# Expert-row prefetch distance in the routed-expert loop: load schedule and slot-reuse waits on the activation queue

A Trainium2 kernel in raw Bass, reviewed for correctness before it was run.

## The reference

~~~python
import numpy as np
import jax
import jax.numpy as jnp
def _softmax(x, axis=-1):
    return jax.nn.softmax(x, axis=axis)
def _gelu(x):
    return jax.nn.gelu(x, approximate=True)
def _silu(x):
    return jax.nn.silu(x)
def _sigmoid(x):
    return jax.nn.sigmoid(x)
def _layernorm(x, axis=-1, eps=1e-05):
    m = jnp.mean(x, axis=axis, keepdims=True)
    v = jnp.var(x, axis=axis, keepdims=True)
    return (x - m) / jnp.sqrt(v + eps)
def _scatter_add(tgt, idx, src, axis=0):
    return tgt.at[idx].add(src)
def _segment_sum(src, seg, n):
    return jax.ops.segment_sum(src, seg, n)
kernel_name = 'mk_seq_preln_d1_jaxref_r8_71c02e'
def setup_inputs(seed: int=0):
    np.random.seed(seed)
    _w = jnp.asarray
    def _L0_attn_setup():
        import jax, jax.numpy as jnp
        import numpy as np
        N_HEADS = 16
        N_KV_HEADS = 4
        MAX_TIMESCALE = 10000.0
        def rms_norm(x):
            var = jnp.mean(jnp.square(x.astype(jnp.float32)), axis=-1, keepdims=True)
            return (x * jax.lax.rsqrt(var + 1e-06)).astype(x.dtype)
        def rotate_half(x):
            x1, x2 = jnp.split(x, 2, axis=-1)
            return jnp.concatenate([-x2, x1], axis=-1)
        def sine_table(features, length):
            fraction = jnp.arange(0, features, 2, dtype=jnp.float32) / features
            inv_freq = 1.0 / MAX_TIMESCALE ** fraction
            sinusoid = jnp.arange(length, dtype=jnp.float32)[:, None] * inv_freq[None, :]
            sinusoid = jnp.concatenate([sinusoid, sinusoid], axis=-1)
            return (jnp.sin(sinusoid), jnp.cos(sinusoid))
        key = jax.random.key(seed)
        ks = jax.random.split(key, 5)
        B, T, C = (2, 128, 256)
        N, K = (N_HEADS, N_KV_HEADS)
        H = C // N
        init_std = np.sqrt(2.0 / (5.0 * C))
        wang_std = 2.0 / 24 / np.sqrt(N * H)
        x = jax.random.normal(ks[0], (B, T, C), dtype=jnp.float32)
        q_kernel = jax.random.normal(ks[1], (C, N * H), dtype=jnp.float32) * init_std
        k_kernel = jax.random.normal(ks[2], (C, K * H), dtype=jnp.float32) * init_std
        v_kernel = jax.random.normal(ks[3], (C, K * H), dtype=jnp.float32) * init_std
        out_kernel = jax.random.normal(ks[4], (N * H, C), dtype=jnp.float32) * wang_std
        return {'x': x, 'q_kernel': q_kernel, 'k_kernel': k_kernel, 'v_kernel': v_kernel, 'out_kernel': out_kernel}
    _L0_attn_in = _L0_attn_setup()
    def _L0_ffn_setup():
        import jax, jax.numpy as jnp
        import numpy as np
        TOP_K = 4
        key = jax.random.key(seed)
        ks = jax.random.split(key, 8)
        B, S, H = (1, 128, 256)
        E, I = (60, 176)
        I_SH = 704
        s = 0.02
        return {'hidden_states': jax.random.normal(ks[0], (B, S, H), jnp.float32), 'gate_w': jax.random.normal(ks[1], (E, H), jnp.float32) * s, 'shared_gate_w': jax.random.normal(ks[2], (1, H), jnp.float32) * s, 'w13': jax.random.normal(ks[3], (E, 2 * I, H), jnp.float32) * s, 'w2': jax.random.normal(ks[4], (E, H, I), jnp.float32) * s, 'se_gate_up_w': jax.random.normal(ks[5], (2 * I_SH, H), jnp.float32) * s, 'se_down_w': jax.random.normal(ks[6], (H, I_SH), jnp.float32) * s}
    _L0_ffn_in = _L0_ffn_setup()
    _d = {'L0_attn_x': _L0_attn_in['x'], 'L0_attn_q_kernel': _L0_attn_in['q_kernel'], 'L0_attn_k_kernel': _L0_attn_in['k_kernel'], 'L0_attn_v_kernel': _L0_attn_in['v_kernel'], 'L0_attn_out_kernel': _L0_attn_in['out_kernel'], 'L0_ffn_gate_w': _L0_ffn_in['gate_w'], 'L0_ffn_shared_gate_w': _L0_ffn_in['shared_gate_w'], 'L0_ffn_w13': _L0_ffn_in['w13'], 'L0_ffn_w2': _L0_ffn_in['w2'], 'L0_ffn_se_gate_up_w': _L0_ffn_in['se_gate_up_w'], 'L0_ffn_se_down_w': _L0_ffn_in['se_down_w']}
    _x0 = _d['L0_attn_x']
    _d['L0_attn_x'] = jax.random.normal(jax.random.fold_in(jax.random.key(seed), 1), (2, 1024, 256), dtype=_x0.dtype)
    del _x0
    return _d
def reference(L0_attn_x, L0_attn_q_kernel, L0_attn_k_kernel, L0_attn_v_kernel, L0_attn_out_kernel, L0_ffn_gate_w, L0_ffn_shared_gate_w, L0_ffn_w13, L0_ffn_w2, L0_ffn_se_gate_up_w, L0_ffn_se_down_w):
    def _L0_attn_ref(x, q_kernel, k_kernel, v_kernel, out_kernel):
        import jax, jax.numpy as jnp
        import numpy as np
        N_HEADS = 16
        N_KV_HEADS = 4
        MAX_TIMESCALE = 10000.0
        def rms_norm(x):
            var = jnp.mean(jnp.square(x.astype(jnp.float32)), axis=-1, keepdims=True)
            return (x * jax.lax.rsqrt(var + 1e-06)).astype(x.dtype)
        def rotate_half(x):
            x1, x2 = jnp.split(x, 2, axis=-1)
            return jnp.concatenate([-x2, x1], axis=-1)
        def sine_table(features, length):
            fraction = jnp.arange(0, features, 2, dtype=jnp.float32) / features
            inv_freq = 1.0 / MAX_TIMESCALE ** fraction
            sinusoid = jnp.arange(length, dtype=jnp.float32)[:, None] * inv_freq[None, :]
            sinusoid = jnp.concatenate([sinusoid, sinusoid], axis=-1)
            return (jnp.sin(sinusoid), jnp.cos(sinusoid))
        B, T, C = x.shape
        N, K = (N_HEADS, N_KV_HEADS)
        G = N // K
        H = C // N
        q = rms_norm(jnp.dot(x, q_kernel))
        k = rms_norm(jnp.dot(x, k_kernel))
        v = jnp.dot(x, v_kernel)
        q = q.reshape(B, T, K, G, H)
        k = k.reshape(B, T, K, H)
        v = v.reshape(B, T, K, H)
        sin, cos = sine_table(H, T)
        qcos = cos[None, :, None, None, :]
        qsin = sin[None, :, None, None, :]
        kcos = cos[None, :, None, :]
        ksin = sin[None, :, None, :]
        q = (q * qcos + rotate_half(q) * qsin).astype(x.dtype)
        k = (k * kcos + rotate_half(k) * ksin).astype(x.dtype)
        scale = jax.lax.rsqrt(jnp.array(H, dtype=jnp.float32)).astype(q.dtype)
        logits = jnp.einsum('btkgh,bskh->bkgts', q * scale, k)
        probs = jax.nn.softmax(logits.astype(jnp.float32), axis=-1).astype(logits.dtype)
        encoded = jnp.einsum('bkgts,bskh->btkgh', probs, v)
        encoded = encoded.reshape(B, T, N * H)
        return jnp.dot(encoded, out_kernel)
    def _L0_ffn_ref(hidden_states, gate_w, shared_gate_w, w13, w2, se_gate_up_w, se_down_w):
        import jax, jax.numpy as jnp
        import numpy as np
        TOP_K = 4
        orig_shape = hidden_states.shape
        E, H = gate_w.shape
        I = w2.shape[2]
        x = hidden_states.reshape(-1, H)
        M = x.shape[0]
        gu = x @ se_gate_up_w.T
        I_sh = se_down_w.shape[1]
        shared = jax.nn.silu(gu[:, :I_sh]) * gu[:, I_sh:] @ se_down_w.T
        shared = shared * jax.nn.sigmoid(x @ shared_gate_w.T)
        logits = x @ gate_w.T
        probs = jax.nn.softmax(logits.astype(jnp.float32), axis=-1)
        weights, sel = jax.lax.top_k(probs, TOP_K)
        cw = jnp.zeros((M, E), jnp.float32).at[jnp.arange(M)[:, None], sel].add(weights)
        def step(acc, ews):
            w13_e, w2_e, cw_e = ews
            gu_e = x @ w13_e.T
            h = jax.nn.silu(gu_e[:, :I]) * gu_e[:, I:]
            return (acc + cw_e[:, None] * (h @ w2_e.T), None)
        sparse, _ = jax.lax.scan(step, jnp.zeros((M, H), jnp.float32), (w13, w2, cw.T))
        return (shared + sparse).reshape(orig_shape)
    x = L0_attn_x
    x = x + _L0_attn_ref(_layernorm(x, axis=-1), L0_attn_q_kernel, L0_attn_k_kernel, L0_attn_v_kernel, L0_attn_out_kernel)
    x = x + _L0_ffn_ref(_layernorm(x, axis=-1), L0_ffn_gate_w, L0_ffn_shared_gate_w, L0_ffn_w13, L0_ffn_w2, L0_ffn_se_gate_up_w, L0_ffn_se_down_w)
    return x
_drawn_inputs = setup_inputs
def setup_inputs(seed=0):
    import zlib
    import numpy as np
    out = dict(_drawn_inputs(seed))
    spreads = {}
    factors = {'L0_attn_q_kernel': 8.0,
     'L0_attn_k_kernel': 8.0,
     'L0_attn_v_kernel': 8.0,
     'L0_attn_out_kernel': 8.0,
     'L0_ffn_gate_w': 8.0,
     'L0_ffn_shared_gate_w': 8.0,
     'L0_ffn_w13': 8.0,
     'L0_ffn_w2': 8.0,
     'L0_ffn_se_gate_up_w': 3.997,
     'L0_ffn_se_down_w': 4.004}
    for name, (base, spread) in spreads.items():
        noise = np.random.default_rng([zlib.crc32(name.encode()), seed]).standard_normal(out[name].shape)
        drawn = base * np.exp(spread * noise) if base else spread * noise
        out[name] = jnp.asarray(drawn.astype(out[name].dtype))
    for name, factor in factors.items():
        out[name] = (out[name] * factor).astype(out[name].dtype)
    return out
~~~

## The kernel before

This version passed the check below.

Parts that the change does not touch are left out, as marked.

~~~python
import concourse.bass as bass
from concourse import mybir
from contextlib import ExitStack
def attention_moe_block(nc, x_in, wq_in, wk_in, wv_in, wo_in, gate_in, w13_in, w2_in,
                        sup_in, sdown_in, cos_in, sin_in, out):
    fp32 = mybir.dt.float32
    f32r = mybir.dt.float32r
    i32 = mybir.dt.int32
    u32 = mybir.dt.uint32
    ALU = mybir.AluOpType
    ACT = mybir.ActivationFunctionType
    X_AXIS = mybir.AxisListType.X
    P = 128
    TOK, C = x_in.shape
    KC = C // P
    NB = 2
    T = TOK // NB
    NT = TOK // P
    TB = T // P
    HD = 16
    NKV = wk_in.shape[1] // HD
    NH = wq_in.shape[1] // HD
    G = NH // NKV
    QC = 512
    NQC = T // QC
    TQ = QC // P
    KVC = NKV * HD
    QK = C + KVC
    NPAIR = NH // 2
    SLOTS = 4
    E = gate_in.shape[1] - 1
    TOPK = 4
    F2 = w13_in.shape[2] // KC
    F = F2 // 2
    FH = F // 2
    W13 = KC * F2
    WE = W13 + 2 * C
    NTILE = (TOK * TOPK + (P - 1) * E) // P
    RING = 8
    RELAY = 3
    ROW = C + 1 + 2 * TOPK
    R_ID, R_W, R_E = C, C + 1, C + 1 + TOPK
    NACC = 2
    NXS = 8
    FS = sup_in.shape[1] // 2
    NFS = (FS + P - 1) // P
    HALVES = 2 * NKV * (T // P)
    STEPS = HALVES // 2
    NSB, NPB, LAG = 3, 6, 2
    def dram(name, shape, dt):
        return nc.dram_tensor(name, shape, dt, kind="Internal").ap()
    sorted_rows = dram("sorted_rows", (NTILE * P, ROW), fp32)
    acc = [dram(f"token_sum{a}", (TOK + P, C), fp32) for a in range(NACC)]
    x_tiles = x_in.rearrange("(t p) c -> p t c", p=P)
    out_tiles = out.rearrange("(t p) c -> p t c", p=P)
    ctx = ExitStack()
    with ctx:
        def keep(name, shape, dt=fp32):
            return ctx.enter_context(nc.sbuf_tensor(name, shape, dt))
        def sem(name):
            return ctx.enter_context(nc.semaphore(name))
        def sb(scope, name, shape, dt=fp32):
            return scope.enter_context(nc.sbuf_tensor(name, shape, dt))
        def ps(scope, name, cols):
            return scope.enter_context(nc.psum_tensor(name, [P, cols], fp32))
        xres = keep("xres", [P, NT, C])
        ident = keep("ident", [P, P])
        tri = keep("tri", [P, P])
        ones = keep("ones", [P, P])
        iota_e = keep("iota_e", [P, E])
        eps = keep("eps", [P, 2])
        init_row = keep("init_row", [P, ROW])
        token_id = keep("token_id", [P, NT], i32)
        iota_i = keep("iota_i", [P, E], i32)
        gw = keep("gw", [P, KC, E + 1])
        macc = keep("macc", [P, 2, E])
        lg = keep("lg", [P, NT, E + 1])
        top = keep("top", [P, NT, TOPK])
        chosen = keep("chosen", [P, NT, TOPK])
        rank = keep("rank", [P, NT, TOPK])
        rows = keep("rows", [P, NT, ROW])
        x2T = keep("x2T", [P, KC, TOK])
        sa = ExitStack()
        cos = sb(sa, "cos", [P, TB, HD])
        sin = sb(sa, "sin", [P, TB, HD])
        wqkv = sb(sa, "wqkv", [P, KC, C + 2 * KVC])
        wo = sb(sa, "wo", [P, KC, C])
        var = sb(sa, "var", [P, TB * 2])
        newton = sb(sa, "newton", [P, TB * 2])
        qst = sb(sa, "qst", [P, NPAIR, T], f32r)
        kst = sb(sa, "kst", [P, 2, NKV, T], f32r)
        vext = sb(sa, "vext", [P, TB, NKV, 32])
        sa1 = ExitStack()
        st = sb(sa1, "st", [P, TB, 6])
        mv = sb(sa1, "mv", [P, TB, 2])
        rstd = sb(sa1, "rstd", [P, TB])
        xn = sb(sa1, "xn", [P, TB, C])
        xnT = sb(sa1, "xnT", [P, 2, C])
        sq_junk = sb(sa1, "sq_junk", [P, QK])
        msq = sb(sa1, "msq", [P, TB, 2])
        rinv = sb(sa1, "rinv", [P, TB, 2])
        raw = sb(sa1, "raw", [P, TB, QK])
        rc_t = sb(sa1, "rc_t", [P, QK])
        rs_t = sb(sa1, "rs_t", [P, QK])
        qkr = sb(sa1, "qkr", [P, 2, QK])
        qsplit = sb(sa1, "qsplit", [P, 2, NH, SLOTS, HD], f32r)
        ksplit = sb(sa1, "ksplit", [P, 2, NKV, 2 * SLOTS, HD], f32r)
        sa1.close()
        sa2 = ExitStack()
        probs = sb(sa2, "probs", [P, NPB, 2 * QC])
        enr = sb(sa2, "enr", [P, 2, QC])
        rsum = sb(sa2, "rsum", [P, 2, TQ, G])
        enc = sb(sa2, "enc", [P, NQC, TQ, C])
        encT = sb(sa2, "encT", [P, 2, 2 * C])
        st2 = sb(sa2, "st2", [P, TQ, 6])
        mv2 = sb(sa2, "mv2", [P, TQ, 2])
        xn2 = sb(sa2, "xn2", [P, TQ, C])
        xt2 = sb(sa2, "xt2", [P, 2, 2 * C])
        lg_now = sb(sa2, "lg_now", [P, TQ, E])
        top_now = sb(sa2, "top_now", [P, TQ, 8])
        topi_now = sb(sa2, "topi_now", [P, TQ, 8], u32)
        e_now = sb(sa2, "e_now", [P, TQ * TOPK])
        hot = sb(sa2, "hot", [P, TQ, TOPK, E])
        mask = sb(sa2, "mask", [P, TQ, E])
        mask_sum = sb(sa2, "mask_sum", [P, E])
        hr = sb(sa2, "hr", [P, TQ, TOPK, E])
        sa2.close()
        sa.close()
        sm = ExitStack()
        sup = sb(sm, "sup", [P, KC, 2 * FS])
        sdown = sb(sm, "sdown", [P, NFS, C])
        ring = sb(sm, "ring", [P, RING * WE])
        hot_base = sb(sm, "hot_base", [P, 2, TOPK, E])
        ex = sb(sm, "ex", [P, NT, E + 1])
        den = sb(sm, "den", [P, NT, 2])
        top4 = sb(sm, "top4", [P, NT, TOPK])
        sgate = sb(sm, "sgate", [P, NT])
        cnt = sb(sm, "cnt", [P, 8, E])
        cnt_i = sb(sm, "cnt_i", [P, 3, E], i32)
        tile_row = sb(sm, "tile_row", [P, 1])
        eid = sb(sm, "eid", [P, 2])
        eid_b = sb(sm, "eid_b", [P, P])
        expert_of = sb(sm, "expert_of", [P, NTILE])
        expert_i = sb(sm, "expert_i", [1, NTILE], i32)
        slot_f = sb(sm, "slot_f", [P, NT, TOPK])
        slot = sb(sm, "slot", [P, NT * TOPK], i32)
        sg = sb(sm, "sg", [P, 2, QC])
        shT = sb(sm, "shT", [P, NFS, QC])
        xs = sb(sm, "xs", [P, NXS, ROW])
        xsT = sb(sm, "xsT", [P, 2, C])
        hg = sb(sm, "hg", [P, 2, F])
        hh = sb(sm, "hh", [P, 2, F])
        hT = sb(sm, "hT", [FH, 2, 2 * P])
        cw4 = sb(sm, "cw4", [P, 8, TOPK])
        cw = sb(sm, "cw", [P, 8])
        ys = sb(sm, "ys", [P, 4, C])
        fin = sb(sm, "fin", [P, NACC, 2, TQ, C])
        sm.close()
        sp1 = ExitStack()
        p_xT = [ps(sp1, f"p_xT{i}", 512) for i in range(2)]
        p_qkv = [ps(sp1, f"p_qkv{i}", 512) for i in range(2)]
        p_st = [ps(sp1, f"p_st{i}", 4 * P) for i in range(3)]
        sp1.close()
        sp2 = ExitStack()
        p_s = [ps(sp2, f"p_s{i}", 2 * QC) for i in range(NSB)]
        p_o = ps(sp2, "p_o", QC)
        bench = ps(sp2, "bench", QC)
        sp2.close()
        sp5 = ExitStack()
        p_g = [ps(sp5, f"p_g{i}", QC) for i in range(2)]
        p_u = [ps(sp5, f"p_u{i}", QC) for i in range(2)]
        p_d = [ps(sp5, f"p_d{i}", 512) for i in range(2)]
        p_tot = ps(sp5, "p_tot", 512)
        p_eid = ps(sp5, "p_eid", 512)
        sp5.close()
# ... lines 176 to 254 left out
        y_ready = sem("y_ready")
        y_added = [sem(f"y_added{a}") for a in range(NACC)]
        acc_loaded = [sem(f"acc_loaded{c}") for c in range(NT // TQ)]
        acc_summed = sem("acc_summed")
        out_ready = sem("out_ready")
        out_stored = sem("out_stored")
        ROUNDS = NQC * NKV
        USTEPS = NQC * STEPS
# ... lines 263 to 270 left out
        NJOB = sum(map(len, jobs.values())) + len(last_jobs)
# ... lines 272 to 274 left out
        ENGINES = 4
# ... lines 276 to 285 left out
        def _(sp):
# ... lines 287 to 296 left out
            sp.dma_start(sorted_rows.rearrange("(t p) c -> p t c", p=P),
                         init_row[:, :].unsqueeze(1).to_broadcast([P, NTILE, ROW])).then_inc(sorted_init, 16)
            for a in range(NACC):
                sp.dma_start(acc[a].rearrange("(t p) c -> p t c", p=P),
                             init_row[:, 0:C].unsqueeze(1).to_broadcast([P, TOK // P + 1, C])).then_inc(sorted_init, 16)
# ... lines 302 to 320 left out
            def refill(e, s):
                free_at = sp.value_load(cnt_i[0:1, 2, bass.ds(e - RING, 1)], min_val=1, max_val=NTILE + 1)
                sp.wait_ge(tiles_done, free_at)
                load_expert(e, s)
# ... lines 325 to 328 left out
            NR = (E - RING) // RING
# ... lines 330 to 336 left out
            for e in range(E - RELAY, E):
                relay(e, e % RING)
            nacc = [(NTILE - a + NACC - 1) // NACC for a in range(NACC)]
            for a in range(NACC):
                sp.wait_ge(y_added[a], 16 * nacc[a])
            for c in range(NT // TQ):
                if c >= 2:
                    sp.wait_ge(acc_summed, c - 1)
                for a in range(NACC):
                    sp.dma_start(fin[:, a, c % 2, :, :],
                                 acc[a][c * QC:(c + 1) * QC, :].rearrange("(t p) c -> p t c", p=P))\
# ... lines 348 to 356 left out
        def _(pool):
# ... lines 358 to 372 left out
            g.iota(iota_i[:, :], [[1, E]], base=0, channel_multiplier=0).then_inc(const_step, 1)
            pool.wait_ge(const_step, 2)
            g.memset(kst[64:128, 0, :, :].bitcast(fp32), 0.0).then_inc(const_step, 1)
            pool.wait_ge(const_step, 3)
            g.memset(kst[0:64, 1, :, :].bitcast(fp32), 0.0).then_inc(const_step, 1)
            pool.wait_ge(const_step, 4)
            g.tensor_copy(iota_e[:, :], iota_i[:, :])
            g.tensor_copy(rows[:, :, R_ID].bitcast(i32), token_id[:, :])
            g.affine_select(out=ident[:, :], in_=ident[:, :], compare_op=ALU.not_equal, fill=1.0, base=0,
                            pattern=[[-1, P]], channel_multiplier=1)
            g.affine_select(out=tri[:, :], in_=tri[:, :], compare_op=ALU.is_gt, fill=0.0, base=0,
                            pattern=[[1, P]], channel_multiplier=-1).then_inc(consts_ready, 1)
            with pool.Fori(0, NB, 1) as b:
                for i in range(TB):
                    n = b * TB + i + 1
                    if i >= 2:
                        pool.wait_ge(stack_in_psum, 3 * (n - 2))
                    wait_apart(pool, roped, n)
                    k_src = qkr[:, i % 2, C:QK].rearrange("p (h o d) -> p h o d", o=1, d=HD)\
                        .to_broadcast([P, NKV, SLOTS, HD])
                    high = ksplit[:, i % 2, :, 0:2 * SLOTS:2, :]
                    low = ksplit[:, i % 2, :, 1:2 * SLOTS:2, :]
                    nc.gpsimd.tensor_copy(high, k_src).then_inc(k_high, 1)
                    pool.wait_ge(k_high, n)
                    nc.gpsimd.tensor_tensor(low, k_src, high.bitcast(fp32), ALU.subtract).then_inc(k_split, 1)
                stage_end(pool, b * 2 + 1)
                for qc in range(NQC):
                    tile = b * TB + qc * TQ
                    wait_apart(pool, xn2_ready, tile + TQ)
                    nc.gpsimd.tensor_copy(rows[:, bass.ds(tile, TQ), 0:C], xn2[:, :, :]).then_inc(rows_copied, 1)
                    wait_apart(pool, xt2_ready, 2 * (2 * b + qc) + 2)
                    nc.gpsimd.tensor_copy(x2T[:, :, bass.ds(tile * P, QC)].rearrange("p k (q t) -> p q k t", t=P),
                                          xt2[:, :, :].rearrange("p h (q k t) -> p (h q) k t", q=2, k=KC))\
                        .then_inc(x2T_copied, 1)
                stage_end(pool, b * 2 + 2)
            pool.wait_ge(sorted_init, 16 * (1 + NACC))
            for t in range(NT):
                if t % TQ == 0:
                    pool.wait_ge(slots_ready, t // TQ + 1)
                for k in range(TOPK):
                    pool.indirect_dma_start(
                        sorted_rows, bass.IndirectOffsetOnAxis(ap=slot[:, t * TOPK + k:t * TOPK + k + 1], axis=0),
                        rows[:, t, :], None).then_inc(scattered, 16)
            stage_end(pool, 2 * NB + 1)
            def add_tile(i, d, reuse):
                a = d % NACC
                wait_apart(pool, y_ready, i + 1)
                if reuse:
                    wait_apart(pool, y_added[a], before(i, d) * 16)
                pool.indirect_dma_start(
                    acc[a], bass.IndirectOffsetOnAxis(ap=xs[:, d % NXS, R_ID:R_ID + 1].bitcast(i32), axis=0),
                    ys[:, d % 4, :], None, compute_op=ALU.add).then_inc(y_added[a], 16)
            def before(i, d):
                return (i - d) // NACC + d // NACC if isinstance(i, int) else half_base + d // NACC
            NG = NTILE // NXS
            for i in range(NXS):
                add_tile(i, i, i >= NACC)
            with pool.Fori(1, NG, 1) as g:
                half_base = g * (NXS // NACC)
                for d in range(NXS):
                    add_tile(g * NXS + d, d, True)
            for i in range(NG * NXS, NTILE):
                add_tile(i, i % NXS, True)
        @block.scalar
        def _(act):
            def copy(o, i_, **kw):
                return nc.scalar.activation(o, i_, ACT.Copy, **kw)
            def project_out(b, i):
                act.wait_ge(qkv_in_psum, b * TB + i + 1)
                pq = p_qkv[i % 2]
                nc.scalar.activation(sq_junk[:, 0:C], pq[:, 0:C], ACT.Square, scale=float(C) ** -0.5,
                                     accum_out=msq[:, i, 0:1]).then_inc(squares, 1)
                nc.scalar.activation(sq_junk[:, C:QK], pq[:, C:QK], ACT.Square, scale=float(KVC) ** -0.5,
                                     accum_out=msq[:, i, 1:2]).then_inc(squares, 1)
                copy(vext[:, i, :, 0:HD], pq[:, QK:QK + KVC].rearrange("p (h d) -> p h d", d=HD))
                copy(raw[:, i, :], pq[:, 0:QK]).then_inc(raw_ready, 1)
                act.wait_ge(squares, 2 * (b * TB + i) + 2)
            act.wait_ge(consts_ready, 1)
            with act.Fori(0, NB, 1) as b:
                for i in range(TB):
                    n = b * TB + i + 1
                    act.wait_ge(xT_in_psum, n)
                    if i >= 2:
                        act.wait_ge(qkv_in_psum, n - 2)
                    copy(xnT[:, i % 2, :], p_xT[i % 2][:, 0:C]).then_inc(xT_ready, 1)
                    if i >= 1:
                        project_out(b, i - 1)
                project_out(b, TB - 1)
                for i in range(TB):
                    for part in range(3):
                        act.wait_ge(stack_in_psum, b * 3 * TB + 3 * i + part + 1)
                        pst = p_st[part][:, :].rearrange("p (h t) -> p h t", t=P)
                        cols = slice(i * P, (i + 1) * P)
                        if part < 2:
                            last = copy(qst[:, 4 * part:4 * part + 4, cols], pst)
                        else:
                            copy(kst[0:64, 0, :, cols], pst[0:64])
                            last = copy(kst[64:128, 1, :, cols], pst[64:128])
                        last.then_inc(stack_ready, 1)
                stage_end(act, b * 2 + 1)
                for j in range(2 * USTEPS):
                    act.wait_ge(scores_ready, b * 2 * USTEPS + j + 1)
                    if j >= NPB:
                        act.wait_ge(probs_used, b * USTEPS + (j - NPB) // 2 + 1)
                    nc.scalar.activation(probs[:, j % NPB, :], p_s[j % NSB][:, :], ACT.Exp,
                                         scale=float(HD) ** -0.5).then_inc(probs_ready, 1)
                stage_end(act, b * 2 + 2)
            def shared_silu(c, f):
                n = c * NFS + f + 1
                pf = min(P, FS - f * P)
                act.wait_ge(sgu_in_psum, n)
                if f >= 2:
                    act.wait_ge(sh_ready, n - 2)
                nc.scalar.activation(sg[0:pf, f % 2, :], p_g[f % 2][0:pf, :], ACT.Silu).then_inc(ssilu_ready, 1)
            act.wait_ge(exp_in, 1)
            nc.scalar.activation(ex[:, :, :], ex[:, :, :], ACT.Exp)
            nc.scalar.activation(top4[:, :, :], top4[:, :, :], ACT.Exp).then_inc(exp_out, 1)
            for f in range(NFS):
                shared_silu(0, f)
            act.wait_ge(sh_ready, NFS)
            with act.Fori(1, NT // TQ, 1) as c:
                for f in range(NFS):
                    shared_silu(c, f)
                act.wait_ge(sh_ready, c * NFS + NFS)
            stage_end(act, 2 * NB + 1)
            def load_tile(i, d):
                act.dma_start(xs[:, d % NXS, :], sorted_rows[bass.ds(i * P, P), :]).then_inc(xs_loaded[d % 4], 16)
            def tile(i, d, ahead, reuse_xs, first, scatter_free):
                act.wait_ge(gu_in_psum, i + 1)
                if reuse_xs:
                    act.wait_ge(y_added[d % NACC], scatter_free)
                if ahead:
                    load_tile(i + 4, (d + 4) % NXS)
                if not first:
                    act.wait_ge(h_ready, i - 1)
                nc.scalar.activation(hg[:, d % 2, :], p_gu[d % 2][:, 0:F], ACT.Silu).then_inc(silu_ready, 1)
                if not (first and d == 0):
                    turn(i - 1, d - 1, first)
                if not first:
                    weigh(i - 2, d - 2)
            def turn(i, d, first):
                act.wait_ge(hT_in_psum, i + 1)
                if not first:
                    act.wait_ge(tiles_done, i - 1)
                copy(hT[:, d % 2, :], p_hT[d % 2][0:FH, 0:2 * P]).then_inc(hT_ready, 1)
            def weigh(i, d, reuse=True):
                act.wait_ge(tiles_done, i + 1)
                act.wait_ge(cw_ready, i + 1)
                copy(ys[:, d % 4, :], p_y[d % 2][:, 0:C], scale=cw[:, d % 8:d % 8 + 1]).then_inc(y_ready, 1)
            act.wait_ge(scattered, 16 * NT * TOPK)
            for i in range(4):
                load_tile(i, i)
            for i in range(NXS):
                tile(i, i, True, i >= 4, i < 2, ((i - 4) // NACC + 1) * 16)
            NG = NTILE // NXS
            with act.Fori(1, NG - 1, 1) as g:
                for d in range(NXS):
                    tile(g * NXS + d, d, True, True, False, (g * (NXS // NACC) + (d - 4) // NACC + 1) * 16)
            for i in range((NG - 1) * NXS, NTILE):
                tile(i, i % NXS, i + 4 < NTILE, True, False, ((i - 4) // NACC + 1) * 16)
            turn(NTILE - 1, (NTILE - 1) % NXS, False)
            weigh(NTILE - 2, (NTILE - 2) % NXS)
            weigh(NTILE - 1, (NTILE - 1) % NXS)
        @block.vector
        def _(dve):
            v = nc.vector
            dve.wait_ge(consts_ready, 1)
            dve.wait_ge(x_loaded, 32)
            dve.wait_ge(small_loaded, 16 * 7)
            def rsqrt(value, y, t, eps_, step):
                step(v.tensor_scalar(value, value, eps_, None, ALU.add))
                step(v.tensor_single_scalar(y.bitcast(i32), value.bitcast(i32), 1, ALU.logical_shift_right))
                step(v.tensor_scalar(y.bitcast(i32), y.bitcast(i32), -1.0, float(0x5f3759df), ALU.mult, ALU.add))
                for _ in range(3):
                    step(v.tensor_tensor(t, y, y, ALU.mult))
                    step(v.scalar_tensor_tensor(out=t, in0=t, scalar=-0.5, in1=value, op0=ALU.mult, op1=ALU.mult))
                    step(v.scalar_tensor_tensor(out=y, in0=t, scalar=1.5, in1=y, op0=ALU.add, op1=ALU.mult))
            RSQRT_STEPS = 12 + 1
            with dve.Fori(0, NB, 1) as b:
                done = [0]
                def step(ins):
                    done[0] += 1
                    ins.then_inc(newton_step, 1)
                    dve.wait_ge(newton_step, b * (5 * RSQRT_STEPS) + done[0])
                for i in range(TB):
                    last = v.bn_stats(st[:, i, :], xres[:, bass.ds(b * TB + i, 1), :].rearrange("p a c -> p (a c)"))
                last.then_inc(stats1, 1)
                wait_apart(dve, stats1, 2 * b + 1)
                for i in range(TB):
                    last = v.bn_aggr(mv[:, i, :], st[:, i, :])
                last.then_inc(stats1, 1)
                dve.wait_ge(stats1, 2 * b + 2)
                step(v.tensor_copy(var[:, 0:TB], mv[:, :, 1]))
                rsqrt(var[:, 0:TB], rstd[:, :], newton[:, 0:TB], 1e-5, step)
                for i in range(TB):
                    v.tensor_scalar(xn[:, i, :], xres[:, bass.ds(b * TB + i, 1), :].rearrange("p a c -> p (a c)"),
                                    mv[:, i, 0:1], rstd[:, i:i + 1], ALU.subtract, ALU.mult).then_inc(xn_ready, 1)
                for i in range(TB):
                    n = b * TB + i + 1
                    d = i % 2
                    if i % 4 == 0:
                        dve.wait_ge(raw_ready, n + 3)
                        dve.wait_ge(squares, 2 * (n + 3))
                        four = rinv[:, i:i + 4, :].rearrange("p t k -> p (t k)")
                        step(v.tensor_copy(var[:, 0:8], msq[:, i:i + 4, :].rearrange("p t k -> p (t k)")))
                        rsqrt(var[:, 0:8], four, newton[:, 0:8], 1e-6, step)
                    for lo, hi, k in ((0, C, 0), (C, QK, 1)):
                        heads = (hi - lo) // HD
                        def parts(ap, lo=lo, hi=hi):
                            return ap[:, lo:hi].rearrange("p (h two e) -> p h two e", two=2, e=HD // 2)
                        x_src = parts(raw[:, i, :])
                        v.scalar_tensor_tensor(out=rc_t[:, lo:hi].rearrange("p (h e) -> p h e", e=HD),
                                               in0=raw[:, i, lo:hi].rearrange("p (h e) -> p h e", e=HD),
                                               scalar=rinv[:, i, k:k + 1],
                                               in1=cos[:, i, :].unsqueeze(1).to_broadcast([P, heads, HD]),
                                               op0=ALU.mult, op1=ALU.mult)
                        for h in range(2):
                            last = v.scalar_tensor_tensor(
                                out=parts(rs_t)[:, :, h, :], in0=x_src[:, :, 1 - h, :], scalar=rinv[:, i, k:k + 1],
                                in1=sin[:, i, h * HD // 2:(h + 1) * HD // 2].unsqueeze(1)
                                .to_broadcast([P, heads, HD // 2]), op0=ALU.mult, op1=ALU.mult)
                    last.then_inc(rope_parts, 1)
                    dve.wait_ge(rope_parts, n)
                    if i >= 2:
                        dve.wait_ge(k_split, n - 2)
                    v.tensor_tensor(qkr[:, d, :], rc_t[:, :], rs_t[:, :], ALU.add).then_inc(roped, 1)
                    dve.wait_ge(roped, n)
                    if i >= 2:
                        dve.wait_ge(stack_in_psum, 3 * (n - 2))
                    q_src = qkr[:, d, 0:C].rearrange("p (h o e) -> p h o e", o=1, e=HD)\
                        .to_broadcast([P, NH, 2, HD])
                    high = qsplit[:, d, :, 0:2, :]
                    v.tensor_copy(high, q_src).then_inc(q_high, 1)
                    dve.wait_ge(q_high, n)
                    v.tensor_tensor(qsplit[:, d, :, 2:4, :], q_src, high.bitcast(fp32), ALU.subtract)\
                        .then_inc(q_split, 1)
                stage_end(dve, b * 2 + 1)
                job = [0]
                def on_bench(kind, qc, h):
                    bank = bank_of(job[0])
                    job[0] += 1
                    n = b * NJOB + job[0]
                    if kind == "turn":
                        dve.wait_ge(probs_used, b * USTEPS + (qc + 1) * TB)
                        v.tensor_copy(enr[:, qc % 2, :], p_o[:, :]).then_inc(heads_copied, 1)
                        dve.wait_ge(bench_filled, n)
                        turned = bench[:, :].rearrange("p (t g e) -> p t g e", g=G, e=32)
                        v.reciprocal(rsum[:, qc % 2, :, :], turned[:, :, :, HD]).then_inc(rsum_ready, 1)
                        dve.wait_ge(rsum_ready, b * ROUNDS + qc + 1)
                        r = qc % NKV
                        v.tensor_tensor(enc[:, qc // NKV, :, r * G * HD:(r + 1) * G * HD]
                                        .rearrange("p t (g e) -> p t g e", e=HD), turned[:, :, :, 0:HD],
                                        rsum[:, qc % 2, :, :].unsqueeze(3).to_broadcast([P, TQ, G, HD]),
                                        ALU.mult).then_inc(bench_read, 1)
                        return
                    chunk = 2 * b + qc
                    tile = chunk * TQ
                    four = bass.ds(tile, TQ)
                    if kind == "x2T" and h == 0:
                        wait_apart(dve, bench_read, n - 1)
                        for q in range(TQ):
                            last = v.bn_stats(st2[:, q, :], xres[:, bass.ds(tile + q, 1), :]
                                              .rearrange("p a c -> p (a c)"))
                        last.then_inc(stats2, 1)
                        wait_apart(dve, stats2, 2 * chunk + 1)
                        for q in range(TQ):
                            last = v.bn_aggr(mv2[:, q, :], st2[:, q, :])
                        last.then_inc(stats2, 1)
                        dve.wait_ge(stats2, 2 * chunk + 2)
                        step(v.tensor_copy(var[:, 0:TQ], mv2[:, :, 1]))
                        rsqrt(var[:, 0:TQ], newton[:, TB:TB + TQ], newton[:, 0:TQ], 1e-5, step)
                        if qc:
                            dve.wait_ge(rows_copied, chunk)
                        for q in range(TQ):
                            v.tensor_scalar(xn2[:, q, :], xres[:, bass.ds(tile + q, 1), :]
                                            .rearrange("p a c -> p (a c)"), mv2[:, q, 0:1],
                                            newton[:, TB + q:TB + q + 1], ALU.subtract, ALU.mult)\
                                .then_inc(xn2_ready, 1)
                    dve.wait_ge(bench_filled, n)
                    if kind == "encT":
                        v.tensor_copy(encT[:, h, :], bank[:, :]).then_inc(bench_read, 1)
                    elif kind == "proj":
                        xt = xres[:, bass.ds(tile + 2 * h, 2), :]
                        v.tensor_tensor(xt, xt, bank[:, :].rearrange("p (q c) -> p q c", c=C), ALU.add)\
                            .then_inc(bench_read, 1)
                    elif kind == "x2T":
                        if qc and h == 0:
                            dve.wait_ge(x2T_copied, chunk)
                        v.tensor_copy(xt2[:, h, :], bank[:, :]).then_inc(bench_read, 1)
                        dve.wait_ge(bench_read, n)
# ... lines 663 to 783 left out
            dve.wait_ge(eid_in_psum, 1)
            step(v.tensor_copy(expert_of[:, :], p_eid[:, 0:NTILE]))
            v.tensor_copy(expert_i[:, :], expert_of[0:1, :]).then_inc(tables_ready, 1)
            shared_sums(0)
# ... lines 788 to 797 left out
            def tile_h(i, d, first, last_one, early):
# ... lines 799 to 807 left out
                v.tensor_tensor(hh[:, d % 2, :], hg[:, d % 2, :], p_gu[d % 2][:, F:F2], ALU.mult)\
                    .then_inc(h_ready, 1)
            evacuate(0, 0, True)
            for i in range(NXS):
                tile_h(i, i, i < 1, False, i < 2)
            NG = NTILE // NXS
            with dve.Fori(1, NG, 1) as g:
                for d in range(NXS):
                    tile_h(g * NXS + d, d, False, False, False)
            for i in range(NG * NXS, NTILE):
                tile_h(i, i % NXS, False, i == NTILE - 1, False)
            for c in range(NT // TQ):
                xr = xres[:, c * TQ:(c + 1) * TQ, :]
                dve.wait_ge(acc_loaded[c], 16 * NACC)
                v.tensor_tensor(fin[:, 0, c % 2, :, :], fin[:, 0, c % 2, :, :], fin[:, 1, c % 2, :, :], ALU.add)\
                    .then_inc(acc_summed, 1)
# ... lines 824 to 826 left out
        def _(pe):
# ... lines 828 to 840 left out
            with pe.Fori(0, NB, 1) as b:
# ... lines 842 to 869 left out
                def scores(j):
# ... lines 871 to 873 left out
                    for g in range(2):
                        last = mm(p_s[j % NSB][:, g * QC:(g + 1) * QC], kst[:, g, r, kb * P:(kb + 1) * P],
                                  qst[:, 2 * r + half, qc * QC:(qc + 1) * QC], start=True, stop=True)
                    last.then_inc(scores_ready, 1)
                def values(u):
# ... lines 879 to 888 left out
                def on_bench(kind, qc, h):
# ... lines 890 to 922 left out
                    else:
                        for t in range(TQ):
                            at = t * E
                            mm(bank[:, at:at + E], ones[:, :], macc[:, qc, :], start=True, stop=False)
                            for t_before in range(t):
                                mm(bank[:, at:at + E], ones[:, :], mask[:, t_before, :], start=False, stop=False)
                            last = mm(bank[:, at:at + E], tri[:, :], mask[:, t, :], start=False, stop=True)
                    last.then_inc(bench_filled, 1)
                for u in range(USTEPS + LAG + 2):
# ... lines 932 to 941 left out
                stage_end(pe, b * 2 + 2)
            mm(p_tot[:, 0:E], ones[:, :], macc[:, 0, :], start=True, stop=True).then_inc(totals_in_psum, 1)
            pe.wait_ge(shared_loaded, 48)
            def shared_gate_up(c, f):
# ... lines 946 to 968 left out
            pe.wait_ge(eid_ready, 1)
            mm(p_eid[:, 0:NTILE], eid_b[:, :], ident[:, 0:NTILE], start=True, stop=True).then_inc(eid_in_psum, 1)
            shared_down(0)
            with pe.Fori(1, NT // TQ, 1) as c:
# ... lines 973 to 1001 left out
            def down(i, d, first):
# ... lines 1003 to 1010 left out
                last.then_inc(tiles_done, 1)
            turn_rows(0, 0, 16, True)
            def steady(i, d, group):
                turn_rows(i + 1, d + 1, group, False)
                gate_up(i, d, False)
                turn_h(i - 1, d - 1, False)
                down(i - 2, d - 2, False)
            for i in range(NXS):
                turn_rows(i + 1, i + 1, ((i + 1) // 4 + 1) * 16, i + 1 < 2)
# ... lines 1020 to 1024 left out
            NG = NTILE // NXS
            with pe.Fori(1, NG, 1) as g:
                for d in range(NXS):
                    steady(g * NXS + d, d, (g * (NXS // 4) + (d + 1) // 4 + 1) * 16)
            for i in range(NG * NXS, NTILE + 2):
                if i + 1 < NTILE:
                    turn_rows(i + 1, (i + 1) % NXS, ((i + 1) // 4 + 1) * 16, False)
                if i < NTILE:
                    gate_up(i, i % NXS, False)
                if i - 1 < NTILE:
                    turn_h(i - 1, (i - 1) % NXS, False)
                down(i - 2, (i - 2) % NXS, False)
def _layout(inputs):
    import numpy as np
    a = {k.replace("L0_", ""): np.asarray(v) for k, v in inputs.items()}
    C, P = 256, 128
    E, F2, _ = a["ffn_w13"].shape
    F = a["ffn_w2"].shape[2]
# ... lines 1043 to 1045 left out
    HD, T = 16, a["attn_x"].shape[1]
# ... lines 1047 to 1055 left out
_NAMES = ["x", "wq", "wk", "wv", "wo", "gate", "w13", "w2", "sup", "sdown", "cos", "sin"]
def kernel(**inputs):
# ... lines 1058 to 1060 left out
    from concourse.bass_utils import run_bass_kernel_spmd as _run
    nc = _bacc.Bacc("TRN2", target_bir_lowering=False, num_devices=1)
    arrays, args = {}, []
    for name, a in zip(_NAMES, _layout(inputs)):
        a = _np.ascontiguousarray(a)
        arrays[f"in_{name}_dram"] = a
        args.append(nc.dram_tensor(f"in_{name}_dram", a.shape, _mybir.dt.from_np(a.dtype), kind="ExternalInput").ap())
    shape = inputs["L0_attn_x"].shape
    out = nc.dram_tensor("out_0_dram", (shape[0] * shape[1], shape[2]), _mybir.dt.from_np(_np.dtype("float32")),
# ... lines 1070 to 1074 left out
~~~

## The change

The change names the prefetch distance for sorted expert rows and lowers it from four tiles to three. At step i the scalar queue now loads tile i+3 into the eight-slot `xs` ring. It first waits for the scatter-add of the slot's previous owner, tile i-5, which is one tile older than before. The aim is a slacker reuse wait, so the scalar engine stalls less on the accumulating DMAs while rows still arrive ahead of TensorE.

~~~diff
--- before.py
+++ after.py
@@ -41,8 +41,9 @@
     ROW = C + 1 + 2 * TOPK
     R_ID, R_W, R_E = C, C + 1, C + 1 + TOPK
     NACC = 2
     NXS = 8
+    AHEAD = 3
     FS = sup_in.shape[1] // 2
     NFS = (FS + P - 1) // P
     HALVES = 2 * NKV * (T // P)
     STEPS = HALVES // 2
@@ -499,11 +500,11 @@
                 act.dma_start(xs[:, d % NXS, :], sorted_rows[bass.ds(i * P, P), :]).then_inc(xs_loaded[d % 4], 16)
             def tile(i, d, ahead, reuse_xs, first, scatter_free):
                 act.wait_ge(gu_in_psum, i + 1)
                 if reuse_xs:
-                    act.wait_ge(y_added[d % NACC], scatter_free)
+                    act.wait_ge(y_added[(d + AHEAD) % NACC], scatter_free)
                 if ahead:
-                    load_tile(i + 4, (d + 4) % NXS)
+                    load_tile(i + AHEAD, (d + AHEAD) % NXS)
                 if not first:
                     act.wait_ge(h_ready, i - 1)
                 nc.scalar.activation(hg[:, d % 2, :], p_gu[d % 2][:, 0:F], ACT.Silu).then_inc(silu_ready, 1)
                 if not (first and d == 0):
@@ -519,18 +520,18 @@
                 act.wait_ge(tiles_done, i + 1)
                 act.wait_ge(cw_ready, i + 1)
                 copy(ys[:, d % 4, :], p_y[d % 2][:, 0:C], scale=cw[:, d % 8:d % 8 + 1]).then_inc(y_ready, 1)
             act.wait_ge(scattered, 16 * NT * TOPK)
-            for i in range(4):
+            for i in range(AHEAD):
                 load_tile(i, i)
             for i in range(NXS):
-                tile(i, i, True, i >= 4, i < 2, ((i - 4) // NACC + 1) * 16)
+                tile(i, i, True, i + AHEAD >= NXS, i < 2, ((i + AHEAD - NXS) // NACC + 1) * 16)
             NG = NTILE // NXS
             with act.Fori(1, NG - 1, 1) as g:
                 for d in range(NXS):
-                    tile(g * NXS + d, d, True, True, False, (g * (NXS // NACC) + (d - 4) // NACC + 1) * 16)
+                    tile(g * NXS + d, d, True, True, False, (g * (NXS // NACC) + (d + AHEAD - NXS) // NACC + 1) * 16)
             for i in range((NG - 1) * NXS, NTILE):
-                tile(i, i % NXS, i + 4 < NTILE, True, False, ((i - 4) // NACC + 1) * 16)
+                tile(i, i % NXS, i + AHEAD < NTILE, True, False, ((i + AHEAD - NXS) // NACC + 1) * 16)
             turn(NTILE - 1, (NTILE - 1) % NXS, False)
             weigh(NTILE - 2, (NTILE - 2) % NXS)
             weigh(NTILE - 1, (NTILE - 1) % NXS)
         @block.vector
~~~

## The check

The check is the build for the chip, then a run in the instruction-level simulator with its race detector on. The run must end, and the outputs must be finite and agree with the reference within bounds. The ways it can end:

A. it passes
B. a data race: two accesses to the same memory (SBUF, PSUM or DRAM) that nothing orders, a PSUM bank conflict among them
C. a semaphore race: a wait that different increments can meet, or an increment or clear that is not ordered with a wait and can change what the wait sees
D. deadlock or hang: instructions wait on each other for ever, whether the build finds the cycle, the simulator stops, or the run times out
E. NaN or inf turns up in an output or on the way
F. wrong values: finite, but they differ from the reference by more than the check allows
G. a read of memory that was never written or still holds another tile's data, or an access out of bounds
H. the build refuses the kernel: no space, an operand or instruction that the hardware rules do not allow, or a check of the builder such as low-precision accumulation
I. the chip stops the program with an error

## The review, before the run

Sizes: TOK = 2048, E = 60, so NTILE = (8192 + 127·60)//128 = 123 and NG = 15. ACT runs tiles 0..7 unrolled, 8..111 in the `Fori`, and 112..122 unrolled. It then issues `turn(122)`, `weigh(121)` and `weigh(122)`.

**xs ring.** Tile i+3 goes to slot (i+3)%8, previously owned by tile i-5.
- That tile's add increments `y_added[(i-5)%2]`, which is `y_added[(d + AHEAD) % NACC]`. The target is (i-5)//2+1 additions.
- At i = 5 this is `y_added[0] >= 16`, tile 0. At g=1, d=0 it is `y_added[1]` at (4-3+1)·16 = 32, tile 3. At i = 122 it is `y_added[1]` at 59·16, tile 117. All are right.
- The guard `i + AHEAD >= NXS` starts at i = 5, the first reuse.
- Completion of that add follows `y_ready`, which follows `cw_ready`. So the row-id, weight and matrix reads of the old slot are finished. Safe.

**Load coverage.** The prologue loads 0..2 and step i loads i+3. The last load is tile 122 at i = 119. Each tile is loaded once.

**xs_loaded.** The index is still tile%4 and the count tile//4+1. Load i+3 shares a semaphore with tile i-1. `gu_in_psum >= i+1` comes after the PE call `turn_rows(i+1)`, so tile i-1 has already been awaited. No two loads in flight share a semaphore.

**Deadlock.** `turn_rows(i+1)` needs a load issued at ACT step i-2, after `gu_in_psum >= i-1`, which PE has already produced. The add awaited at step i comes from `weigh(i-5)`, issued at step i-3. No cycle.

**y_added increments.** `add_tile` waits for the previous add on the same accumulator, so one add per semaphore is in flight and the waits are unambiguous.

**ys ring.** This is the place to trust least. `weigh(j)` writes `ys[:, d % 4, :]`, and the DMA in `add_tile(j-4)` may still be reading that slot. `weigh` itself waits only for `tiles_done` and `cw_ready`; its `reuse` argument is unused. The only protection is the `y_added` wait in `tile`, placed there for `xs`.
- Steady state: `weigh(i-2)` at step i needs add i-6 complete. Step i-1 waited for exactly that add. Safe, including i = 6, where step 5 waited for tile 0.
- `weigh(121)` reuses the slot of tile 117. Step 122 waited for tile 117. Safe.
- `weigh(122)` writes slot 2, last filled for tile 118. It needs `y_added[0] >= 60·16 = 960`. ACT's last wait on `y_added[0]` is at step 121, for (116//2+1)·16 = 944, which covers tile 116. Step 122 waits on `y_added[1]`. A step 123 would supply the missing wait, but it does not exist.

In the old code step 122 waited for `y_added[0] >= 960`, so the tail was covered exactly.

Other ordering paths do not close this gap. Pool waits for add 118 before issuing add 120, but Pool's only outgoing signal here is `y_added`, and ACT does not wait on it again. SP's final waits on `y_added` come later and do not feed ACT. From the visible code, `tiles_done` and `cw_ready` come from PE and DVE, with no link to that DMA. Part of DVE's `tile_h` is omitted, but its row weights have no need of a scatter-add. The ordering a kernel author has is the completion semaphore, as the Trainium skill's "DMA: Bandwidth & Descriptors" states.

So the last `copy(ys[:, d % 4, :], ...)` and the scatter-add of tile 118 touch the same SBUF slot unordered. In practice the DMA probably finishes first, so values would likely be right, but an ordering-based detector should report the pair.

**Numerics, shapes and PSUM.** Arithmetic, dtypes, allocations and bank use are unchanged.

Chances: A 10%, B 82%, C 3%, D 2%, E 0.5%, F 1%, G 1%, H 0.3%, I 0.2%.

Forecast: B

## The result

The version failed with a data race.

~~~text
RaceCondition: Single-core race (core 0)
WRITE(ys) without proper synchronization with prior op READ(ys) that updates y_added0 to 960, but this WRITE only waited on y_added0 >= 944. The prior op is SDMA packets on SWDGE queue 0 (qPoolDynamic) engines 0,1,2,3,4,5,6,7,8,9,10,11,12,13,14,15 (#182 on engine 0).
Prior Instruction I-928 :  PL DMACopy out=[dt.float32@token_sum0_set:[[256, 2176], [1, 256]]] in=[dt.float32@ys_set+512:[[1024, 128], [1, 256]], dt.int32@xs_set+1846:[[2120, 128], [1, 1]], R[Pool_last_index_926]] queue=qPoolDynamic mode=Copy oob_is_err=True cce_op=AluOpType.add single_packet=False ant_dge_precooked=False  update:S[y_added0]+=16
Current Instruction I-2419 : ACT Activation wait:S[cw_ready]>=123 out=[dt.float32@ys_set+512:[[1024, 128], [1, 256]]] in=[dt.float32@p_y0_set:[[512, 128], [1, 256]], 0, dt.float32@cw_set+2:[[8, 128], [1, 1]], 0] func=ActivationFunctionType.Copy  update:S[y_ready]++1
~~~

## The repair

A later version passed the same check. Against the failing version:

~~~diff
--- before.py
+++ after.py
@@ -148,19 +148,19 @@
         sg = sb(sm, "sg", [P, 2, QC])
         shT = sb(sm, "shT", [P, NFS, QC])
         xs = sb(sm, "xs", [P, NXS, ROW])
         xsT = sb(sm, "xsT", [P, 2, C])
         hg = sb(sm, "hg", [P, 2, F])
         hh = sb(sm, "hh", [P, 2, F])
         hT = sb(sm, "hT", [FH, 2, 2 * P])
         cw4 = sb(sm, "cw4", [P, 8, TOPK])
         cw = sb(sm, "cw", [P, 8])
-        ys = sb(sm, "ys", [P, 4, C])
+        ys = sb(sm, "ys", [P, NXS, C])
         fin = sb(sm, "fin", [P, NACC, 2, TQ, C])
         sm.close()
         sp1 = ExitStack()
         p_xT = [ps(sp1, f"p_xT{i}", 512) for i in range(2)]
         p_qkv = [ps(sp1, f"p_qkv{i}", 512) for i in range(2)]
         p_st = [ps(sp1, f"p_st{i}", 4 * P) for i in range(3)]
         sp1.close()
         sp2 = ExitStack()
         p_s = [ps(sp2, f"p_s{i}", 2 * QC) for i in range(NSB)]
@@ -416,19 +416,19 @@
                         rows[:, t, :], None).then_inc(scattered, 16)
             stage_end(pool, 2 * NB + 1)
             def add_tile(i, d, reuse):
                 a = d % NACC
                 wait_apart(pool, y_ready, i + 1)
                 if reuse:
                     wait_apart(pool, y_added[a], before(i, d) * 16)
                 pool.indirect_dma_start(
                     acc[a], bass.IndirectOffsetOnAxis(ap=xs[:, d % NXS, R_ID:R_ID + 1].bitcast(i32), axis=0),
-                    ys[:, d % 4, :], None, compute_op=ALU.add).then_inc(y_added[a], 16)
+                    ys[:, d % NXS, :], None, compute_op=ALU.add).then_inc(y_added[a], 16)
             def before(i, d):
                 return (i - d) // NACC + d // NACC if isinstance(i, int) else half_base + d // NACC
             NG = NTILE // NXS
             for i in range(NXS):
                 add_tile(i, i, i >= NACC)
             with pool.Fori(1, NG, 1) as g:
                 half_base = g * (NXS // NACC)
                 for d in range(NXS):
                     add_tile(g * NXS + d, d, True)
@@ -513,19 +513,19 @@
                     weigh(i - 2, d - 2)
             def turn(i, d, first):
                 act.wait_ge(hT_in_psum, i + 1)
                 if not first:
                     act.wait_ge(tiles_done, i - 1)
                 copy(hT[:, d % 2, :], p_hT[d % 2][0:FH, 0:2 * P]).then_inc(hT_ready, 1)
             def weigh(i, d, reuse=True):
                 act.wait_ge(tiles_done, i + 1)
                 act.wait_ge(cw_ready, i + 1)
-                copy(ys[:, d % 4, :], p_y[d % 2][:, 0:C], scale=cw[:, d % 8:d % 8 + 1]).then_inc(y_ready, 1)
+                copy(ys[:, d % NXS, :], p_y[d % 2][:, 0:C], scale=cw[:, d % 8:d % 8 + 1]).then_inc(y_ready, 1)
             act.wait_ge(scattered, 16 * NT * TOPK)
             for i in range(AHEAD):
                 load_tile(i, i)
             for i in range(NXS):
                 tile(i, i, True, i + AHEAD >= NXS, i < 2, ((i + AHEAD - NXS) // NACC + 1) * 16)
             NG = NTILE // NXS
             with act.Fori(1, NG - 1, 1) as g:
                 for d in range(NXS):
                     tile(g * NXS + d, d, True, True, False, (g * (NXS // NACC) + (d + AHEAD - NXS) // NACC + 1) * 16)
~~~

## Which parts matter

Each of these was run through the same check:

- only the part of the repair at lines 157 to 157 (from `ys = sb(sm, "ys", [P, 4, C])`) of the failing version: failed with a data race, as before
- only the part of the repair at lines 425 to 425 (from `ys[:, d % 4, :], None, compute_op=ALU.add).then_inc(y_added[a], 16)`) of the failing version: was refused by the build ("IndexError: index 4 for dimension 1 is out of range [0, 4) for [128, 4, 256]. Note bass does not support negative indexing. /   line 1072, in kernel: attention_moe_block(nc, *args, out) /   line 357, in attention_moe_block: @block.gpsimd")
- only the part of the repair at lines 522 to 522 (from `copy(ys[:, d % 4, :], p_y[d % 2][:, 0:C], scale=cw[:, d % 8:d % 8 + 1]`) of the failing version: was refused by the build ("IndexError: index 4 for dimension 1 is out of range [0, 4) for [128, 4, 256]. Note bass does not support negative indexing. /   line 437, in attention_moe_block: @block.scalar /   line 527, in _: tile(i, i, True, i + AHEAD >= NXS, i < 2, ((i + AHEAD - NXS) // NACC + 1) * 16)")
- the repair without its part at lines 157 to 157 (from `ys = sb(sm, "ys", [P, 4, C])`) of the failing version: was refused by the build ("IndexError: index 4 for dimension 1 is out of range [0, 4) for [128, 4, 256]. Note bass does not support negative indexing. /   line 1072, in kernel: attention_moe_block(nc, *args, out) /   line 357, in attention_moe_block: @block.gpsimd")
- the repair without its part at lines 425 to 425 (from `ys[:, d % 4, :], None, compute_op=ALU.add).then_inc(y_added[a], 16)`) of the failing version: failed with a data race, as before
- the repair without its part at lines 522 to 522 (from `copy(ys[:, d % 4, :], p_y[d % 2][:, 0:C], scale=cw[:, d % 8:d % 8 + 1]`) of the failing version: read memory that it had not written, or went out of bounds ("RuntimeError: Attempt to read data for sbuf tensor ys (id: 89) accessed memory that's potentially conflicting with /   - enr (line 64, ")

## Why

The prefetch change shifted a wait that guarded two rings. `act.wait_ge(y_added[(d + AHEAD) % NACC], scatter_free)` is placed for the reuse of `xs`. In the printed code it is also the only wait that orders the write of `ys` in `weigh` after the scatter-add's read of that slot. `weigh` itself waits for `tiles_done` and `cw_ready` alone; its `reuse` argument is never used.

`ys` has four slots, so `weigh(j)` overwrites the slot that the scatter-add of tile j-4 reads. Step i of `tile` calls `weigh(i - 2)`, so it needs the add of tile i-6.

- Before the change, step i waited for the add of tile i-4. That has the same parity, hence the same accumulator, as tile i-6. A count on one accumulator covers its earlier adds, since `add_tile` waits for the previous add on it.
- After the change, step i waits for the add of tile i-5, on the other accumulator. Tile i-6 is covered by the wait of step i-1.

In steady state that suffices. At the end, two `weigh` calls follow step 122, the last. `weigh(121)` needs tile 117, whose count is (117//2+1)·16 = 944 on `y_added[1]`, and step 122 waits for exactly that. `weigh(122)` needs tile 118, whose count is (118//2+1)·16 = 960 on `y_added[0]`. The last ACT wait on `y_added[0]` is at step 121: ((121+3-8)//2+1)·16 = 944.

The message matches in these fields:

- `cw_ready` at 123, `cw_set+2` and `p_y0_set` fit tile 122.
- `ys_set+512` is slot 2 of 256 elements.
- `xs_set+1846` is 6·265+256, the id column of slot 6, and 118%8 = 6. The Pool loop issues tile 118 at g=14, d=6.
- The prior read takes `y_added0` to 960, against a wait of 944.

When ACT reaches that copy, its waits establish only that adds up to 117 have finished. Add 118 may still be in flight, or not yet issued.

The repair gives `ys` eight slots and indexes it with `d % NXS` in both `weigh` and `add_tile`. The previous owner of the slot is now tile j-8. `weigh(122)` needs tile 114, at 58·16 = 928, below the 944 already awaited. `weigh(121)` needs tile 113, at 57·16 = 912 on `y_added[1]`, below its 944. In the loop, `weigh(i-2)` needs tile i-10, which the wait of step i-1 covers with room. The order now follows from the existing waits, so this is a cure and not a silencing of the check.

All three lines belong to it.

- The larger tensor alone still raced, because both users kept the stride of four.
- Either index alone was refused by the build, as was the pair without the tensor, since slot 4 did not exist.
- Without the change in `add_tile` a data race remained. By the code, the add would read a different slot from the one `weigh` filled for the tiles with d of 4 to 7, 60 of the 123.
- Without the change in `weigh` the add reads slots 4 to 7, which nobody writes, and the check reported a bad read.

Two smaller repairs follow from the counts. One is a wait by ACT for `y_added[(NTILE - 5) % NACC]` to reach `((NTILE - 5) // NACC + 1) * 16`, that is 960, before the last `weigh` (not run). The other is to set `AHEAD` back to 4, which restores the old schedule (not run in this form).

The message names one pair. That the steady-state trips were safe in the failing version rests on the counting above. The run without the `add_tile` line is reported only as a data race, so which accesses it named is not shown. Whether the failing version's values would have been wrong is also not shown.

## On a chip

It could do harm: if the last copy lands in `ys` before the scatter-add of tile 118 has read its rows, tile 122's rows are added at tile 118's token ids, with no error raised; the sums come out wrong where tile 118 holds routed rows. `NTILE` is an upper bound on the tiles needed, and whether tile 118 holds routed rows for the check's inputs is not shown. The Trainium skill's "DMA: Bandwidth & Descriptors" states that only the full completion semaphore shows a DMA is done, and the code has no such wait here. How often the window would be hit is not shown, and no chip run is given.

## The review in hindsight

The review named the failure, the instruction pair and both counts. The deciding step was refusing to treat the moved wait as belonging to `xs` alone: "The only protection is the `y_added` wait in `tile`, placed there for `xs`." It then checked the two calls after the last step separately from the loop, where `weigh(121)` comes out safe and `weigh(122)` does not: it needs 960 and ACT last waited for 944. The tool printed the same two numbers.

It also closed two side paths: Pool's own wait for add 118 gives ACT nothing, and SP's final waits do not feed ACT.

One remark goes beyond the evidence: "In practice the DMA probably finishes first, so values would likely be right". No timing shown supports that. The forecast did not rest on it.

## What to carry to other kernels

When a change moves a wait to a different count, tile or semaphore, list every buffer whose reuse depends on that wait, not only the one beside it; a second ring can ride on it for free. Recompute the needed count against the awaited count for each such buffer, and do the drain after the last trip by hand, because the next trip's wait that covered the loop is missing there. When a ring is deepened as the repair, its allocation, its writer's index and its reader's index must change together; here no part alone passed.
